# A change to a kernel

A Trainium2 kernel in Tile. Each change is traced through the code before it is run; then its result is given, and at the end why.

## The inputs

From the reference program:

~~~python
kernel_name = 'mk_prb_d1_jaxref_r4_b26716'
_drawn_inputs = setup_inputs
def setup_inputs(seed: int=0):
    np.random.seed(seed)
    _w = jnp.asarray
    def _L0_attn_setup():
        import jax, jax.numpy as jnp
        import numpy as np
        import math
        D_MODEL = 512
        NUM_HEADS = 16
        HEAD_DIM = D_MODEL // NUM_HEADS
        key = jax.random.key(seed)
        k_x, k_wqkv, k_bqkv, k_wo, k_bo = jax.random.split(key, 5)
        B, S = (2, 512)
        scale = 1.0 / math.sqrt(D_MODEL)
        return {'x': jax.random.normal(k_x, (B, S, D_MODEL), dtype=jnp.float32), 'w_qkv': jax.random.normal(k_wqkv, (3 * D_MODEL, D_MODEL), dtype=jnp.float32) * scale, 'b_qkv': jax.random.normal(k_bqkv, (3 * D_MODEL,), dtype=jnp.float32) * 0.01, 'w_out': jax.random.normal(k_wo, (D_MODEL, D_MODEL), dtype=jnp.float32) * scale, 'b_out': jax.random.normal(k_bo, (D_MODEL,), dtype=jnp.float32) * 0.01}
    _L0_attn_in = _L0_attn_setup()
    def _L0_ffn_setup():
        import jax, jax.numpy as jnp
        import numpy as np
        HIDDEN = 512
        INTER = 1408
        B, S = (2, 512)
        def _ternary(key, shape):
            return jax.random.randint(key, shape, -1, 2).astype(jnp.float32)
        key = jax.random.key(seed)
        ks = jax.random.split(key, 7)
        x = jax.random.normal(ks[0], (B, S, HIDDEN), dtype=jnp.float32)
        gate_w = _ternary(ks[1], (INTER, HIDDEN))
        up_w = _ternary(ks[2], (INTER, HIDDEN))
        down_w = _ternary(ks[3], (HIDDEN, INTER))
        gate_s = jax.random.uniform(ks[4], (INTER,), minval=0.01, maxval=0.1, dtype=jnp.float32)
        up_s = jax.random.uniform(ks[5], (INTER,), minval=0.01, maxval=0.1, dtype=jnp.float32)
        down_s = jax.random.uniform(ks[6], (HIDDEN,), minval=0.01, maxval=0.1, dtype=jnp.float32)
        return {'x': x, 'gate_w': gate_w, 'up_w': up_w, 'down_w': down_w, 'gate_s': gate_s, 'up_s': up_s, 'down_s': down_s}
    _L0_ffn_in = _L0_ffn_setup()
    _d = {'L0_attn_x': _L0_attn_in['x'], 'L0_attn_w_qkv': _L0_attn_in['w_qkv'], 'L0_attn_b_qkv': _L0_attn_in['b_qkv'], 'L0_attn_w_out': _L0_attn_in['w_out'], 'L0_attn_b_out': _L0_attn_in['b_out'], 'L0_ffn_gate_w': _L0_ffn_in['gate_w'], 'L0_ffn_up_w': _L0_ffn_in['up_w'], 'L0_ffn_down_w': _L0_ffn_in['down_w'], 'L0_ffn_gate_s': _L0_ffn_in['gate_s'], 'L0_ffn_up_s': _L0_ffn_in['up_s'], 'L0_ffn_down_s': _L0_ffn_in['down_s']}
    _x0 = _d['L0_attn_x']
    _d['L0_attn_x'] = jax.random.normal(jax.random.fold_in(jax.random.key(seed), 1), (16, 512, 512), dtype=_x0.dtype)
    del _x0
    return _d
def setup_inputs(seed=0):
    import zlib
    import numpy as np
    out = dict(_drawn_inputs(seed))
    spreads = {}
    factors = {'L0_attn_b_qkv': 8.0, 'L0_attn_b_out': 8.0}
    for name, (base, spread) in spreads.items():
        noise = np.random.default_rng([zlib.crc32(name.encode()), seed]).standard_normal(out[name].shape)
        drawn = base * np.exp(spread * noise) if base else spread * noise
        out[name] = jnp.asarray(drawn.astype(out[name].dtype))
    for name, factor in factors.items():
        out[name] = (out[name] * factor).astype(out[name].dtype)
    return out
~~~

## The kernel

This version passes the check below.

~~~python
import math
from contextlib import ExitStack
import concourse.bass as bass
import concourse.tile as tile
from concourse import mybir
from concourse.masks import make_identity
from concourse._compat import with_exitstack
F16 = mybir.dt.float16
F32 = mybir.dt.float32
I32 = mybir.dt.int32
AF = mybir.ActivationFunctionType
ALU = mybir.AluOpType
AX = mybir.AxisListType
PSUM = bass.MemoryType.PSUM
NB, S, D = 16, 512, 512
H, HD = 16, 32
I = 1408
P = 128
KC = D // P
IC = I // P
NT = S // P
NG = H // 4
EPS = 1e-5
KROW = 99
def newton_rsqrt(nc, y, v, t):
    yi = y.bitcast(I32)
    nc.vector.tensor_scalar(yi, v.bitcast(I32), 1, None, ALU.logical_shift_right)
    nc.vector.tensor_scalar(yi, yi, -1, 0x5F3759DF, ALU.mult, ALU.add)
    for _ in range(3):
        nc.vector.scalar_tensor_tensor(t, v, -0.5, y, ALU.mult, ALU.mult)
        nc.vector.tensor_tensor(t, t, y, ALU.mult)
        nc.vector.scalar_tensor_tensor(y, t, 1.5, y, ALU.add, ALU.mult)
@with_exitstack
def fast_path(ctx, tc, good, x, wqkvT, bqk, bv, woT, bo, wgT, wuT, wdT, gs, us, dsc, out):
    nc = tc.nc
    pool = lambda name, **kw: ctx.enter_context(tc.tile_pool(name=name, bufs=1, **kw))
    cp = pool("const")
    wk = pool("work")
    pp = pool("psum", space=PSUM)
    def tmp32(name, tag="tmp32", bufs=4):
        return wk.tile([P, 512], F32, tag=tag, name=name, bufs=bufs)
    def tmp16(name):
        return wk.tile([P, 512], F16, tag="tmp16", name=name, bufs=4)
    def mm(name, dt=F32):
        return pp.tile([P, 512], dt, tag="mm", name=name, bufs=3)
    ident = cp.tile([P, P], F32, name="ident")
    make_identity(nc, ident)
    ident16 = cp.tile([P, P], F16, name="ident16")
    nc.vector.tensor_copy(ident16, ident)
    sel = cp.tile([32, 4, P], F16, name="sel")
    sel16 = cp.tile([32, 16], F32, name="sel16")
    nc.vector.tensor_tensor(sel16, ident[0:32, 0:16], ident[0:32, 16:32], ALU.add)
    nc.vector.tensor_copy(
        sel.rearrange("p i (j d) -> p (i j) d", j=4), sel16.unsqueeze(2).to_broadcast([32, 16, 32])
    )
    mask = cp.tile([P, 512], mybir.dt.bfloat16, name="mask")
    nc.gpsimd.memset(mask, 0.0)
    nc.gpsimd.affine_select(
        mask[:, 384:512], mask[:, 384:512], [[-1, P]], ALU.is_ge, -1e30, base=0, channel_multiplier=1
    )
    bqk_c = cp.tile([P, 8], F32, name="bqk_c")
    nc.sync.dma_start(bqk_c, bqk)
    nc.vector.tensor_scalar(bqk_c[:, 0:4], bqk_c[:, 0:4], 16.0 / math.sqrt(HD), None, ALU.mult)
    nc.vector.tensor_scalar(bqk_c[:, 4:8], bqk_c[:, 4:8], 8.0, None, ALU.mult)
    bv_b = cp.tile([P, 512], F32, name="bv_b")
    nc.sync.dma_start(bv_b, bv.partition_broadcast(P))
    nc.vector.tensor_scalar(bv_b, bv_b, 32.0, None, ALU.mult)
    bo_b = cp.tile([P, 512], F32, name="bo_b")
    nc.sync.dma_start(bo_b, bo.partition_broadcast(P))
    ds_b = cp.tile([P, 512], F32, name="ds_b")
    nc.sync.dma_start(ds_b, dsc.partition_broadcast(P))
    flags = cp.tile([P, 48], F32, name="flags")
    vmin = cp.tile([P, NT], F32, name="vmin")
    nc.gpsimd.memset(vmin, 3e38)
    gsus = tmp32("gsus")
    gs_c, us_c = gsus[:, 0:IC], gsus[:, IC : 2 * IC]
    nc.sync.dma_start(gs_c, gs)
    nc.sync.dma_start(us_c, us)
    def absmax(col, src, axis=AX.X):
        nc.vector.tensor_reduce(flags[:, col : col + 1], src, axis, ALU.max, apply_absolute_value=True)
    absmax(42, bqk_c[:, 0:4])
    absmax(43, bqk_c[:, 4:8])
    absmax(44, bv_b)
    absmax(45, gs_c)
    absmax(46, us_c)
    gt_c = cp.tile([P, IC], F32, name="gt_c")
    nc.vector.tensor_scalar(gt_c, gs_c, 2.0 ** -11, None, ALU.mult)
    gu_c = cp.tile([P, IC], F32, name="gu_c")
    nc.vector.scalar_tensor_tensor(gu_c, gs_c, 2.0 ** -17, us_c, ALU.mult, ALU.mult)
    NS = 2
    QSt = [cp.tile([P, 4, 512], F16, name=f"QS{n}") for n in range(NS)]
    KSt = [cp.tile([P, 4, 512], F16, name=f"KS{n}") for n in range(NS)]
    for n in range(NS):
        nc.gpsimd.memset(KSt[n][96:99], 2.0 ** -9)
        nc.gpsimd.memset(KSt[n][96:98], 4.0)
        nc.gpsimd.memset(KSt[n][96:97], 8192.0)
    wq_h = cp.tile([P, KC, 3 * D], F16, name="wq_h")
    wq_l = cp.tile([P, KC, 3 * D], F16, name="wq_l")
    wo_h = cp.tile([P, KC, D], F16, name="wo_h")
    wo_l = cp.tile([P, KC, D], F16, name="wo_l")
    wg = cp.tile([P, KC, I], F16, name="wg")
    wu = cp.tile([P, KC, I], F16, name="wu")
    wd = cp.tile([P, IC, D], F16, name="wd")
    def load_split(src, h, l, name):
        n = src.shape[1]
        t = tmp32(name)
        nc.sync.dma_start(t[:, :n], src)
        nc.scalar.mul(h, t[:, :n], 256.0)
        nc.vector.scalar_tensor_tensor(l, t[:, :n], 256.0, h, ALU.mult, ALU.subtract)
    def load_exact(src, h, col, name):
        n = src.shape[1]
        t = tmp32(name)
        nc.sync.dma_start(t[:, :n], src)
        nc.scalar.copy(h, t[:, :n])
        nc.vector.scalar_tensor_tensor(
            t[:, :n], t[:, :n], 1.0, h, ALU.mult, ALU.not_equal, accum_out=flags[:, col : col + 1]
        )
    def load_wqkv(part):
        for kc in range(KC):
            load_split(
                wqkvT[kc * P : (kc + 1) * P, part * 512 : part * 512 + 512],
                wq_h[:, kc, part * 512 : part * 512 + 512],
                wq_l[:, kc, part * 512 : part * 512 + 512],
                f"wst_{part}_{kc}",
            )
    def load_wo():
        for kc in range(KC):
            load_split(woT[kc * P : (kc + 1) * P, :], wo_h[:, kc, :], wo_l[:, kc, :], f"wo_{kc}")
    def load_gu(c0):
        c1 = min(c0 + 512, I)
        for kc in range(KC):
            load_exact(wgT[kc * P : (kc + 1) * P, c0:c1], wg[:, kc, c0:c1], 3 * kc + c0 // 512, f"wg_{kc}_{c0}")
            load_exact(wuT[kc * P : (kc + 1) * P, c0:c1], wu[:, kc, c0:c1], 12 + 3 * kc + c0 // 512, f"wu_{kc}_{c0}")
    def load_wd():
        for ic in range(IC):
            load_exact(wdT[ic * P : (ic + 1) * P, :], wd[:, ic, :], 24 + ic, f"wd_{ic}")
    events = []
    def at(when, fn, *a):
        events.append((when, len(events), fn, a))
    class Fill:
        def __init__(self):
            self.items, self.total = [], 0.0
        def pe(self, dur, fn, *a):
            self.items.append((dur, fn, a))
            self.total += dur
        def after(self, lag, fn, *a):
            self.items.append((None, fn, a, lag))
        def place(self, t0, length):
            t, k = t0, length / max(self.total, 1e-9)
            for it in self.items:
                if it[0] is None:
                    at(t + it[3], it[1], *it[2])
                else:
                    at(t, it[1], *it[2])
                    t += it[0] * k
    def mm_group(f, ps, ops, piece=4):
        n = len(ops)
        def run(k0, k1):
            for k in range(k0, k1):
                l, r = ops[k]()
                nc.tensor.matmul(ps(), l, r, start=(k == 0), stop=(k == n - 1))
        for k0 in range(0, n, piece):
            k1 = min(k0 + piece, n)
            f.pe(0.2135 * (k1 - k0), run, k0, k1)
    class Lazy:
        def __init__(self, make):
            self.make, self.t = make, None
        def __call__(self):
            if self.t is None:
                self.t = self.make()
            return self.t
    st = [dict() for _ in range(NB)]
    grp = {}
    def ln_load(b):
        s = st[b]
        s["xs"] = []
        for tb in range(NT):
            xc = wk.tile([P, 512], F32, tag="xc", name=f"xc_{b}_{tb}", bufs=4)
            nc.sync.dma_start(xc, x[b, tb * P : (tb + 1) * P, :])
            s["xs"].append(xc)
        s["mv"] = wk.tile([P, NT, 2], F32, tag="mv", name=f"mv_{b}", bufs=2)
        s["bs"] = wk.tile([P, NT, 6], F32, tag="bs", name=f"bs_{b}", bufs=1)
    def ln_stat(b, tb):
        s = st[b]
        nc.vector.bn_stats(s["bs"][:, tb, :], s["xs"][tb])
        nc.vector.bn_aggr(s["mv"][:, tb, :], s["bs"][:, tb, :])
    def ln_rstd(b):
        s = st[b]
        v, y, t = (wk.tile([P, NT], F32, tag="ln_" + n, name=f"ln_{n}_{b}", bufs=1) for n in "vyt")
        nc.vector.tensor_scalar(v, s["mv"][:, :, 1], EPS, 2.0 ** -20, ALU.add, ALU.mult)
        nc.vector.tensor_tensor(vmin, vmin, s["mv"][:, :, 1], ALU.min)
        newton_rsqrt(nc, y, v, t)
        s["rstd"] = y
    def ln_norm(b, tb):
        s = st[b]
        xc = s["xs"][tb]
        nc.vector.tensor_scalar(
            xc, xc, s["mv"][:, tb, 0:1], s["rstd"][:, tb : tb + 1], ALU.subtract, ALU.mult
        )
    def ln_tr(f, b, kc):
        s = st[b]
        ps = Lazy(lambda: mm(f"lnT_{b}_{kc}"))
        def tr():
            if kc == 0:
                s["xh"] = wk.tile([P, KC, 512], F16, tag="xh", name=f"xh_{b}", bufs=2)
                s["xl"] = wk.tile([P, KC, 512], F16, tag="xl", name=f"xl_{b}", bufs=2)
            for tb in range(NT):
                nc.tensor.transpose(
                    ps()[:, tb * P : (tb + 1) * P], s["xs"][tb][:, kc * P : (kc + 1) * P], ident
                )
        f.pe(0.45, tr)
        f.after(0.3, lambda: nc.scalar.copy(s["xh"][:, kc, :], ps()))
        f.after(1.0, lambda: nc.vector.tensor_tensor(s["xl"][:, kc, :], ps(), s["xh"][:, kc, :], ALU.subtract))
    def qk_proj(f, b, g, which):
        s = st[b]
        off = which * 512 + g * P
        nm = f"{b}_{g}_{which}"
        ps = Lazy(lambda: mm("qk_" + nm))
        t = Lazy(lambda: tmp32("qkt_" + nm))
        h = Lazy(lambda: tmp16("qkh_" + nm))
        l = Lazy(lambda: tmp16("qkl_" + nm))
        mm_group(
            f,
            ps,
            [
                (lambda w=w, xx=xx, kc=kc: (w[:, kc, off : off + P], s[xx][:, kc, :]))
                for w, xx in ((wq_h, "xh"), (wq_h, "xl"), (wq_l, "xh"))
                for kc in range(KC)
            ],
        )
        sc = 2.0 ** -14 / math.sqrt(HD) if which == 0 else 2.0 ** -15
        bias = bqk_c[:, 4 * which + g : 4 * which + g + 1]
        f.after(0.3, lambda: nc.scalar.activation(t(), ps(), AF.Identity, bias=bias, scale=sc))
        f.after(1.2, lambda: nc.vector.tensor_copy(h(), t()))
        f.after(1.8, lambda: nc.gpsimd.tensor_tensor(l(), t(), h(), ALU.subtract))
        s[("qk", g, which)] = (h, l)
    def qk_place(b, g):
        slot = (b * NG + g) % NS
        for which in (0, 1):
            h, l = st[b].pop(("qk", g, which))
            dst = (QSt if which == 0 else KSt)[slot]
            order = (h, h, l) if which == 0 else (h, l, h)
            for r, src in enumerate(order):
                nc.sync.dma_start(dst[32 * r : 32 * r + 32], src())
    def v_proj(f, b, tb):
        s = st[b]
        ps = Lazy(lambda: mm(f"v_{b}_{tb}"))
        t = Lazy(lambda: tmp32(f"vt_{b}_{tb}"))
        if tb == 0:
            s["vh"] = Lazy(lambda: wk.tile([P, NT, 512], F16, tag="vh", name=f"vh_{b}", bufs=2))
            s["vl"] = Lazy(lambda: wk.tile([P, NT, 512], F16, tag="vl", name=f"vl_{b}", bufs=2))
        mm_group(
            f,
            ps,
            [
                (lambda w=w, xx=xx, kc=kc: (s[xx][:, kc, tb * P : (tb + 1) * P], w[:, kc, 1024:1536]))
                for xx, w in (("xh", wq_h), ("xh", wq_l), ("xl", wq_h))
                for kc in range(KC)
            ],
        )
        def cast():
            nc.vector.scalar_tensor_tensor(t(), ps(), 2.0 ** -13, bv_b, ALU.mult, ALU.add)
            nc.vector.tensor_copy(s["vh"]()[:, tb, :], t())
        f.after(0.3, cast)
        f.after(
            1.5, lambda: nc.gpsimd.tensor_tensor(s["vl"]()[:, tb, :], t(), s["vh"]()[:, tb, :], ALU.subtract)
        )
    def s1_step(when, b, g, j, i):
        slot = (b * NG + g) % NS
        c = j * 4 + i
        n = (i + 1) * P
        ps = Lazy(lambda: pp.tile([P, 512], F32, tag="s1", name=f"s1_{b}_{g}_{j}_{i}", bufs=2))
        d = grp[(b, g)]
        def score():
            nc.tensor.matmul(
                ps()[:, :n],
                QSt[slot][0:96, j, i * P : (i + 1) * P],
                KSt[slot][0:96, j, 0:n],
                start=True,
                stop=True,
            )
        def rowmax():
            nc.vector.tensor_tensor_reduce(
                ps()[:, :n], ps()[:, :n], mask[:, 512 - n :], -(2.0 ** -7), 3e38, ALU.add, ALU.min,
                d["negm"]()[:, c : c + 1],
            )
        def rowsum():
            nc.scalar.activation(
                ps()[:, :n], ps()[:, :n], AF.Exp, bias=d["negm"]()[:, c : c + 1], scale=-1.0,
                accum_out=d["den"]()[:, c : c + 1],
            )
        at(when, score)
        at(when + 0.35, rowmax)
        at(when + 0.55 + 0.15 + 0.001 * n, rowsum)
    def s1_fin(when, b, g):
        slot = (b * NG + g) % NS
        d = grp[(b, g)]
        nm = f"{b}_{g}"
        pc = Lazy(lambda: wk.tile([P, 80], F16, tag="pc", name="pc_" + nm, bufs=1))
        ps = Lazy(lambda: pp.tile([P, 512], F16, tag="s2", name="mT_" + nm, bufs=2))
        mT = Lazy(lambda: wk.tile([80, P], F16, tag="mT", name="mTs_" + nm, bufs=2))
        def pieces():
            p, negm, den = pc(), d["negm"](), d["den"]()
            r1 = wk.tile([P, 16], F32, tag="r1", name="r1_" + nm, bufs=1)
            r2 = wk.tile([P, 16], F32, tag="r2", name="r2_" + nm, bufs=1)
            rd = wk.tile([P, 16], F32, tag="rd", name="rd_" + nm, bufs=1)
            nc.vector.tensor_scalar(p[:, 32:48], negm, 2.0 ** -6, None, ALU.mult)
            nc.vector.scalar_tensor_tensor(r1, p[:, 32:48], -64.0, negm, ALU.mult, ALU.add)
            nc.vector.tensor_scalar(p[:, 48:64], r1, 32.0, None, ALU.mult)
            nc.vector.scalar_tensor_tensor(r2, p[:, 48:64], -(2.0 ** -5), r1, ALU.mult, ALU.add)
            nc.vector.tensor_scalar(p[:, 64:80], r2, 2.0 ** 16, None, ALU.mult)
            nc.vector.reciprocal(
                rd.rearrange("p (i j) -> p j i", i=4), den.rearrange("p (j i) -> p j i", i=4)
            )
            nc.vector.tensor_scalar(p[:, 0:16], rd, 512.0, None, ALU.mult)
            nc.vector.scalar_tensor_tensor(p[:, 16:32], rd, 512.0, p[:, 0:16], ALU.mult, ALU.subtract)
        def place():
            nc.vector.tensor_copy(mT(), ps()[:80, :P])
            nc.sync.dma_start(QSt[slot][96:99].rearrange("p j (i c) -> p (j i) c", i=4), mT()[32:80])
            d["rT"] = mT()[0:32]
        at(when, pieces)
        at(when + 1.2, lambda: nc.tensor.transpose(ps()[:80, :P], pc(), ident16))
        at(when + 1.5, place)
    def s2_step(when, b, g, kb, js):
        d = grp[(b, g)]
        slot = (b * NG + g) % NS
        nm = f"{b}_{g}_{kb}_{js[0]}"
        n = S - kb * P
        w = n * len(js)
        ps = Lazy(lambda: pp.tile([P, 512], F32, tag="s2", name="s2_" + nm, bufs=2))
        p32 = Lazy(lambda: tmp32("p_" + nm, "p32", 3))
        ph = Lazy(lambda: wk.tile([P, 512], F16, tag="ph", name="ph_" + nm, bufs=7))
        pl = Lazy(lambda: wk.tile([P, 512], F16, tag="pl", name="pl_" + nm, bufs=7))
        def score():
            for u, j in enumerate(js):
                nc.tensor.matmul(
                    ps()[:, u * n : (u + 1) * n],
                    KSt[slot][0:KROW, j, kb * P : (kb + 1) * P],
                    QSt[slot][0:KROW, j, kb * P : 512],
                    start=True,
                    stop=True,
                )
        def causal():
            dg = p32()[:, :w].rearrange("p (u n) -> p u n", n=n)[:, :, 0:P]
            nc.gpsimd.affine_select(
                dg, dg, [[0, len(js)], [1, P]], ALU.is_ge, 0.0, base=0, channel_multiplier=-1
            )
        at(when, score)
        at(when + 0.35, lambda: nc.scalar.activation(p32()[:, :w], ps()[:, :w], AF.Exp, scale=2.0 ** -7))
        at(when + 0.95, causal)
        at(when + 1.5, lambda: nc.scalar.mul(ph()[:, :w], p32()[:, :w], 2.0 ** 15))
        at(
            when + 2.1,
            lambda: nc.vector.scalar_tensor_tensor(
                pl()[:, :w], p32()[:, :w], 2.0 ** 15, ph()[:, :w], ALU.mult, ALU.subtract
            ),
        )
        for u, j in enumerate(js):
            d[("p", kb, j)] = tuple(
                (lambda z=z, u=u: z()[:, u * n : (u + 1) * n]) for z in (ph, pl)
            )
    def av_step(when, b, g, kb):
        d = grp[(b, g)]
        def run(ps_i, vn, pi):
            for j in range(4):
                f = g * P + j * 32
                nc.tensor.matmul(
                    d["av"]()[j * 32 : (j + 1) * 32, kb * P : 512],
                    st[b][vn]()[:, kb, f : f + 32],
                    d[("p", kb, j)][pi](),
                    start=(kb == 0 and ps_i == 0),
                    stop=(kb == 3 and ps_i == 2),
                    skip_group_check=True,
                )
        for ps_i, (vn, pi) in enumerate((("vh", 0), ("vl", 0), ("vh", 1))):
            at(when + 0.3 * ps_i, run, ps_i, vn, pi)
    def av_fin(when, b, g):
        d = grp[(b, g)]
        nm = f"{b}_{g}"
        R = Lazy(lambda: pp.tile([P, 512], F32, tag="s2", name="R_" + nm, bufs=2))
        r = Lazy(lambda: tmp32("Rs_" + nm, "r32", 1))
        oh = Lazy(lambda: wk.tile([P, 512], F16, tag="oh", name="oh_" + nm, bufs=5))
        ol = Lazy(lambda: wk.tile([P, 512], F16, tag="ol", name="ol_" + nm, bufs=5))
        def spread():
            for i in range(4):
                nc.tensor.matmul(R()[:, i * P : (i + 1) * P], sel[:, i, :], d["rT"], start=True, stop=True)
        at(when - 1.3, spread)
        at(when - 0.9, lambda: nc.scalar.copy(r(), R()))
        at(
            when + 0.3,
            lambda: nc.vector.scalar_tensor_tensor(r(), d["av"](), 2.0 ** -24, r(), ALU.mult, ALU.mult),
        )
        at(when + 1.2, lambda: nc.scalar.copy(oh(), r()))
        at(when + 1.9, lambda: nc.gpsimd.tensor_tensor(ol(), r(), oh(), ALU.subtract))
        st[b][("o", g)] = (oh, ol)
    def ffn_chunk(f, b, ic):
        s = st[b]
        nm = f"{b}_{ic}"
        pg = Lazy(lambda: mm("g_" + nm))
        pu = Lazy(lambda: mm("u_" + nm))
        t = Lazy(lambda: tmp32("ft_" + nm))
        hh = Lazy(lambda: wk.tile([P, 512], F16, tag="hh", name="hh_" + nm, bufs=11))
        hl = Lazy(lambda: wk.tile([P, 512], F16, tag="hl", name="hl_" + nm, bufs=11))
        s[("hd", ic)] = (hh, hl)
        ops = lambda w: [
            (lambda xx=xx, kc=kc: (w[:, kc, ic * P : (ic + 1) * P], s[xx][:, kc, :]))
            for kc in range(KC)
            for xx in ("xh", "xl")
        ]
        mm_group(f, pg, ops(wg))
        f.after(0.3, lambda: nc.scalar.activation(t(), pg(), AF.Tanh, scale=gt_c[:, ic : ic + 1]))
        f.after(1.1, lambda: nc.vector.scalar_tensor_tensor(t(), t(), 1.0, pg(), ALU.add, ALU.mult))
        mm_group(f, pu, ops(wu))
        f.after(
            0.3,
            lambda: nc.vector.scalar_tensor_tensor(t(), pu(), gu_c[:, ic : ic + 1], t(), ALU.mult, ALU.mult),
        )
        f.after(1.2, lambda: nc.scalar.copy(hh(), t()))
        f.after(2.0, lambda: nc.gpsimd.tensor_tensor(hl(), t(), hh(), ALU.subtract))
    def down_tile(f, b, tb):
        s = st[b]
        ps = Lazy(lambda: mm(f"dn_{b}_{tb}"))
        xr = Lazy(lambda: wk.tile([P, 512], F32, tag="xr", name=f"xr_{b}_{tb}", bufs=1))
        y = Lazy(lambda: wk.tile([P, 512], F32, tag="y", name=f"y_{b}_{tb}", bufs=4))
        s[("y", tb)] = y
        f.after(0.0, lambda: nc.sync.dma_start(xr(), x[b, tb * P : (tb + 1) * P, :]))
        f.after(2.5, lambda: nc.gpsimd.tensor_tensor(xr(), xr(), bo_b, ALU.add))
        mm_group(
            f,
            ps,
            [
                (lambda ic=ic, u=u: (s[("hd", ic)][u]()[:, tb * P : (tb + 1) * P], wd[:, ic, :]))
                for ic in range(IC)
                for u in range(2)
            ],
        )
        f.after(
            0.3, lambda: nc.vector.scalar_tensor_tensor(y(), ps(), 2.0 ** -4, ds_b, ALU.mult, ALU.mult)
        )
        f.after(1.1, lambda: nc.gpsimd.tensor_tensor(y(), y(), xr(), ALU.add))
    def out_tile(f, b, tb):
        s = st[b]
        ps = Lazy(lambda: mm(f"op_{b}_{tb}"))
        mm_group(
            f,
            ps,
            [
                (lambda g=g, u=u, w=w: (s[("o", g)][u]()[:, tb * P : (tb + 1) * P], w[:, g, :]))
                for g in range(NG)
                for u, w in ((0, wo_h), (0, wo_l), (1, wo_h))
            ],
        )
        f.after(
            0.3,
            lambda: nc.vector.scalar_tensor_tensor(
                s[("y", tb)](), ps(), 2.0 ** -13, s[("y", tb)](), ALU.mult, ALU.add
            ),
        )
        f.after(1.2, lambda: nc.sync.dma_start(out[b, tb * P : (tb + 1) * P, :], s[("y", tb)]()))
    ranges = cp.tile([P, 44], F32, name="ranges")
    rng_src = [(wq_h, kc, 512 * k) for k in range(3) for kc in range(KC)]
    rng_src += [(wo_h, kc, 0) for kc in range(KC)]
    rng_cols = {38: (0, 4), 39: (4, 8), 40: (8, 12), 41: (12, 16)}
    for col, w in ((35, wg), (36, wu), (37, wd)):
        k0 = len(rng_src)
        if w is wd:
            rng_src += [(w, ic, 0) for ic in range(IC)]
        else:
            rng_src += [(w, kc, c0) for kc in range(KC) for c0 in (0, 704)]
        rng_cols[col] = (k0, len(rng_src))
    def weight_range(k):
        w, a, c0 = rng_src[k]
        n = 704 if (w is wg or w is wu) else 512
        nc.vector.tensor_reduce(
            ranges[:, k : k + 1], w[:, a, c0 : c0 + n], AX.X, ALU.max, apply_absolute_value=True
        )
    def count_good():
        for col, (k0, k1) in rng_cols.items():
            nc.vector.tensor_reduce(flags[:, col : col + 1], ranges[:, k0:k1], AX.X, ALU.max)
        nc.vector.tensor_reduce(flags[:, 47:48], vmin, AX.X, ALU.min, negate=True)
        ps = mm("flagT")
        nc.tensor.transpose(ps[:48, :P], flags, ident)
        m = cp.tile([48, 1], F32, name="flag_max")
        nc.vector.tensor_reduce(m, ps[:48, :P], AX.X, ALU.max)
        ps1 = mm("flagR")
        nc.tensor.transpose(ps1[:1, :48], m, ident[:48, :48])
        lim = tmp32("limits")[:1, :144].rearrange("o (k n) -> o k n", k=3)
        lo, hi, ok = lim[:, 0, :], lim[:, 1, :], lim[:, 2, :]
        nc.gpsimd.memset(lo, -3e38)
        nc.gpsimd.memset(lo[:, 38:42], 4.0)
        nc.gpsimd.memset(lo[:, 45:47], 2.0 ** -6)
        nc.gpsimd.memset(hi, 0.0)
        nc.gpsimd.memset(hi[:, 35:38], 1.0)
        nc.gpsimd.memset(hi[:, 38:42], 256.0)
        nc.gpsimd.memset(hi[:, 42:43], 64 * 16.0 / math.sqrt(HD))
        nc.gpsimd.memset(hi[:, 43:44], 64 * 8.0)
        nc.gpsimd.memset(hi[:, 44:45], 64 * 32.0)
        nc.gpsimd.memset(hi[:, 45:47], 0.12)
        nc.gpsimd.memset(hi[:, 47:48], -(2.0 ** -40))
        nc.vector.tensor_tensor(lo, ps1[:1, :48], lo, ALU.is_ge)
        nc.vector.tensor_tensor(hi, ps1[:1, :48], hi, ALU.is_le)
        nc.vector.tensor_tensor(ok, lo, hi, ALU.mult)
        nc.vector.tensor_reduce(lo[:, 0:1], ok, AX.X, ALU.add)
        nc.vector.tensor_copy(good, lo[:, 0:1])
    NSLOT = NB * NG
    start = 0.0
    load_wqkv(0)
    load_wqkv(1)
    def attention_slot(s, t0, T):
        if s + 1 < NSLOT:
            b, g = divmod(s + 1, NG)
            grp[(b, g)] = dict(
                negm=Lazy(lambda: wk.tile([P, 16], F32, tag="negm", name=f"negm_{b}_{g}", bufs=2)),
                den=Lazy(lambda: wk.tile([P, 16], F32, tag="den", name=f"den_{b}_{g}", bufs=2)),
                av=Lazy(lambda: pp.tile([P, 512], F32, tag="av", name=f"av_{b}_{g}", bufs=1)),
            )
            for k in range(16):
                s1_step(t0 + T * 0.84 * k / 16, b, g, k // 4, k % 4)
            s1_fin(t0 + T * 0.84 + 1.2, b, g)
        if s >= 0:
            b, g = divmod(s, NG)
            t = t0 + 2.0
            dt = T * 0.80 / 11
            for kb in range(4):
                per = (1, 1, 2, 4)[kb]
                for j in range(0, 4, per):
                    s2_step(t, b, g, kb, tuple(range(j, j + per)))
                    t += dt
                av_step(t - dt + 3.4, b, g, kb)
            av_fin(t - dt + 4.7, b, g)
            if s + 2 < NSLOT:
                at(t - dt + 0.6, qk_place, *divmod(s + 2, NG))
    def fillers(s):
        f = Fill()
        b, g = divmod(s, NG)
        if s + 2 < NSLOT:
            for which in (0, 1):
                qk_proj(f, *divmod(s + 2, NG), which)
        if g == 1 and b > 0:
            for tb in range(NT):
                out_tile(f, b - 1, tb)
        if g == 1 and b + 1 < NB:
            for kc in range(KC):
                ln_tr(f, b + 1, kc)
        for ic in (range(6), range(6, 8), range(8, IC), ())[g]:
            ffn_chunk(f, b, ic)
        if g == 2 and b + 1 < NB:
            for tb in range(NT):
                v_proj(f, b + 1, tb)
        if g == 3:
            for tb in range(NT):
                down_tile(f, b, tb)
        return f
    ln_load(0)
    for tb in range(NT):
        ln_stat(0, tb)
    ln_rstd(0)
    for tb in range(NT):
        ln_norm(0, tb)
    f = Fill()
    for kc in range(KC):
        ln_tr(f, 0, kc)
    f.pe(1.5, lambda: None)
    for s in (0, 1):
        for which in (0, 1):
            qk_proj(f, 0, s, which)
        f.after(3.5, qk_place, 0, s)
    f.place(-30.0, 14.0)
    at(-25.0, load_wqkv, 2)
    f = Fill()
    for tb in range(NT):
        v_proj(f, 0, tb)
    f.place(-16.0, 15.0)
    for k, c0 in enumerate((0, 512, 1024)):
        at(-15.9 + 4 * k, load_gu, c0)
    at(0.0, load_wd)
    at(5.0, load_wo)
    attention_slot(-1, -16.0, 16.0)
    events.sort(key=lambda e: e[:2])
    for _, _, fn, a in events:
        fn(*a)
    del events[:]
    for s in range(NSLOT):
        b, g = divmod(s, NG)
        f = fillers(s)
        T = f.total + 7.4
        attention_slot(s, start, T)
        f.place(start, T)
        if g == 0 and b + 1 < NB:
            at(start, ln_load, b + 1)
            for tb in range(NT):
                at(start + 8 + 4 * tb, ln_stat, b + 1, tb)
            at(start + 24, ln_rstd, b + 1)
            for tb in range(NT):
                at(start + 26 + 2 * tb, ln_norm, b + 1, tb)
        if s >= 8 and s - 8 < len(rng_src):
            at(start + 0.5 * T, weight_range, s - 8)
        if s == NSLOT - 2:
            at(start, count_good)
        start += T
    f = Fill()
    for tb in range(NT):
        out_tile(f, NB - 1, tb)
    f.place(start + 3.0, 12.0)
    events.sort(key=lambda e: e[:2])
    with tc.manual_schedule(engines={mybir.EngineType.PE}):
        for _, _, fn, a in events:
            fn(*a)
@with_exitstack
def general_path(ctx, tc, x, wqkvT, bqk, bv, woT, bo, wgT, wuT, wdT, gs, us, dsc, out):
    nc = tc.nc
    pool = lambda name, n, **kw: ctx.enter_context(tc.tile_pool(name=name, bufs=n, **kw))
    cp, wk, tp = pool("g_const", 1), pool("g_work", 1), pool("g_tmp", 2)
    pp = pool("g_psum", 2, space=PSUM)
    mm = lambda name: pp.tile([P, 512], F32, tag="mm", name=name)
    ident = cp.tile([P, P], F32, name="g_ident")
    make_identity(nc, ident)
    mask = cp.tile([P, 512], F32, name="g_mask")
    nc.gpsimd.memset(mask, 0.0)
    nc.gpsimd.affine_select(
        mask[:, 384:512], mask[:, 384:512], [[-1, P]], ALU.is_ge, -3e38, base=0, channel_multiplier=1
    )
    wq_s = cp.tile([P, KC, 3 * D], F32, name="g_wq")
    wo_s = cp.tile([P, KC, D], F32, name="g_wo")
    wg_s = cp.tile([P, KC, I], F32, name="g_wg")
    wu_s = cp.tile([P, KC, I], F32, name="g_wu")
    wd_s = cp.tile([P, IC, D], F32, name="g_wd")
    for dst, src in ((wq_s, wqkvT), (wo_s, woT), (wg_s, wgT), (wu_s, wuT), (wd_s, wdT)):
        nc.sync.dma_start(dst, src.rearrange("(k p) f -> p k f", p=P))
    b_c = cp.tile([P, 8], F32, name="g_bqk")
    gs_c = cp.tile([P, IC], F32, name="g_gs")
    us_c = cp.tile([P, IC], F32, name="g_us")
    for dst, src in ((b_c, bqk), (gs_c, gs), (us_c, us)):
        nc.sync.dma_start(dst, src)
    bv_b = cp.tile([P, 512], F32, name="g_bv")
    bo_b = cp.tile([P, 512], F32, name="g_bo")
    ds_b = cp.tile([P, 512], F32, name="g_ds")
    for dst, src in ((bv_b, bv), (bo_b, bo), (ds_b, dsc)):
        nc.sync.dma_start(dst, src.partition_broadcast(P))
    with tc.For_i(0, NB, 1) as b:
        xT = wk.tile([P, KC, 512], F32, name="g_xT")
        qk = wk.tile([P, 8, 512], F32, name="g_qk")
        v = wk.tile([P, NT, 512], F32, name="g_v")
        o = wk.tile([P, KC, 512], F32, name="g_o")
        hd = wk.tile([P, IC, 512], F32, name="g_hd")
        for tb in range(NT):
            xc = tp.tile([P, 512], F32, name=f"g_x{tb}", tag="t")
            nc.sync.dma_start(xc, x[bass.ds(b, 1), tb * P : (tb + 1) * P, :].rearrange("o p f -> (o p) f"))
            bs = tp.tile([P, 6], F32, name=f"g_bs{tb}", tag="bs")
            mv = tp.tile([P, 2], F32, name=f"g_mv{tb}", tag="mv")
            r = tp.tile([P, 3], F32, name=f"g_r{tb}", tag="r")
            nc.vector.bn_stats(bs, xc)
            nc.vector.bn_aggr(mv, bs)
            nc.vector.tensor_scalar(r[:, 0:1], mv[:, 1:2], EPS, None, ALU.add)
            newton_rsqrt(nc, r[:, 1:2], r[:, 0:1], r[:, 2:3])
            nc.vector.tensor_scalar(xc, xc, mv[:, 0:1], r[:, 1:2], ALU.subtract, ALU.mult)
            ps = mm(f"g_tr{tb}")
            for kc in range(KC):
                nc.tensor.transpose(ps[:, kc * P : (kc + 1) * P], xc[:, kc * P : (kc + 1) * P], ident)
            nc.scalar.copy(
                xT[:, :, tb * P : (tb + 1) * P], ps.rearrange("p (k n) -> p k n", k=KC)
            )
        for c in range(8):
            ps = mm(f"g_qk{c}")
            for kc in range(KC):
                nc.tensor.matmul(
                    ps, wq_s[:, kc, c * P : (c + 1) * P], xT[:, kc, :], start=(kc == 0), stop=(kc == KC - 1)
                )
            nc.scalar.activation(qk[:, c, :], ps, AF.Identity, bias=b_c[:, c : c + 1])
        for tb in range(NT):
            ps = mm(f"g_v{tb}")
            for kc in range(KC):
                nc.tensor.matmul(
                    ps,
                    xT[:, kc, tb * P : (tb + 1) * P],
                    wq_s[:, kc, 2 * D : 3 * D],
                    start=(kc == 0),
                    stop=(kc == KC - 1),
                )
            nc.vector.tensor_tensor(v[:, tb, :], ps, bv_b, ALU.add)
        for c in range(KC):
            av = pp.tile([P, 512], F32, tag="av", name=f"g_av{c}")
            for j in range(4):
                rows = slice(32 * j, 32 * j + 32)
                for i in range(NT):
                    n = (i + 1) * P
                    tag = f"{c}_{j}_{i}"
                    ps = mm(f"g_s{tag}")
                    nc.tensor.matmul(
                        ps[:, :n],
                        qk[rows, c, i * P : (i + 1) * P],
                        qk[rows, 4 + c, 0:n],
                        start=True,
                        stop=True,
                        tile_position=(32 * j, 0),
                    )
                    sc = tp.tile([P, 512], F32, tag="t", name=f"g_sc{tag}")
                    m = tp.tile([P, 2], F32, tag="m", name=f"g_m{tag}")
                    nc.vector.scalar_tensor_tensor(
                        sc[:, :n], ps[:, :n], 1.0 / math.sqrt(HD), mask[:, 512 - n :], ALU.mult, ALU.add
                    )
                    nc.vector.tensor_reduce(m[:, 0:1], sc[:, :n], AX.X, ALU.max, negate=True)
                    nc.scalar.activation(
                        sc[:, :n], sc[:, :n], AF.Exp, bias=m[:, 0:1], accum_out=m[:, 1:2]
                    )
                    nc.vector.reciprocal(m[:, 1:2], m[:, 1:2])
                    nc.vector.tensor_scalar(sc[:, :n], sc[:, :n], m[:, 1:2], None, ALU.mult)
                    pt = mm(f"g_pt{tag}")
                    for kb in range(i + 1):
                        nc.tensor.transpose(
                            pt[:, kb * P : (kb + 1) * P], sc[:, kb * P : (kb + 1) * P], ident
                        )
                    pT = tp.tile([P, 512], F32, tag="pT", name=f"g_pT{tag}")
                    nc.scalar.copy(pT[:, :n], pt[:, :n])
                    for kb in range(i + 1):
                        nc.tensor.matmul(
                            av[rows, i * P : (i + 1) * P],
                            v[:, kb, c * P + 32 * j : c * P + 32 * j + 32],
                            pT[:, kb * P : (kb + 1) * P],
                            start=(kb == 0),
                            stop=(kb == i),
                            skip_group_check=True,
                        )
            nc.vector.tensor_copy(o[:, c, :], av)
        for ic in range(IC):
            pss = []
            for nm, w in (("g", wg_s), ("u", wu_s)):
                ps = mm(f"g_f{nm}{ic}")
                for kc in range(KC):
                    nc.tensor.matmul(
                        ps, w[:, kc, ic * P : (ic + 1) * P], xT[:, kc, :], start=(kc == 0), stop=(kc == KC - 1)
                    )
                pss.append(ps)
            t = tp.tile([P, 512], F32, tag="t", name=f"g_t{ic}")
            e = tp.tile([P, 512], F32, tag="pT", name=f"g_e{ic}")
            nc.vector.tensor_scalar(t, pss[0], gs_c[:, ic : ic + 1], 0.5, ALU.mult, ALU.mult)
            nc.scalar.activation(e, t, AF.Tanh)
            nc.vector.scalar_tensor_tensor(t, e, 1.0, t, ALU.add, ALU.mult)
            nc.vector.scalar_tensor_tensor(hd[:, ic, :], pss[1], us_c[:, ic : ic + 1], t, ALU.mult, ALU.mult)
        for tb in range(NT):
            tok = slice(tb * P, (tb + 1) * P)
            ps = mm(f"g_dn{tb}")
            for ic in range(IC):
                nc.tensor.matmul(ps, hd[:, ic, tok], wd_s[:, ic, :], start=(ic == 0), stop=(ic == IC - 1))
            po = mm(f"g_op{tb}")
            for kc in range(KC):
                nc.tensor.matmul(po, o[:, kc, tok], wo_s[:, kc, :], start=(kc == 0), stop=(kc == KC - 1))
            y = tp.tile([P, 512], F32, tag="t", name=f"g_y{tb}")
            xr = tp.tile([P, 512], F32, tag="pT", name=f"g_xr{tb}")
            nc.sync.dma_start(xr, x[bass.ds(b, 1), tok, :].rearrange("o p f -> (o p) f"))
            nc.vector.tensor_tensor(xr, xr, bo_b, ALU.add)
            nc.vector.tensor_tensor(xr, po, xr, ALU.add)
            nc.vector.tensor_tensor(y, ps, ds_b, ALU.mult)
            nc.vector.tensor_tensor(y, y, xr, ALU.add)
            nc.sync.dma_start(out[bass.ds(b, 1), tok, :].rearrange("o p f -> (o p) f"), y)
def _program(tc, a, out):
    nc = tc.nc
    pick = lambda q, bq: (a["x"], a[q], a[bq]) + tuple(
        a[k] for k in ("bv", "woT", "bo", "wgT", "wuT", "wdT", "gs", "us", "dsc")
    )
    with tc.tile_pool(name="flag", bufs=1) as fp:
        good = fp.tile([1, 1], I32, name="good")
        fast_path(tc, good, *pick("wqkvP", "bqkP"), out)
        n = nc.values_load(good, min_val=0, max_val=48)
        with tc.If(n < 48):
            general_path(tc, *pick("wqkvT", "bqk"), out)
def kernel(**inputs):
    import numpy as np
    import concourse.bacc as bacc
    from concourse.bass_utils import run_bass_kernel_spmd
    a = {k.split("_", 1)[1]: np.asarray(v) for k, v in inputs.items()}
    def perm(w):
        qk = w[:1024].reshape(8, 4, 32, -1).swapaxes(1, 2).reshape(1024, -1)
        return np.concatenate([qk, w[1024:].reshape(512, -1)], 0)
    bq = a["attn_b_qkv"]
    feeds = [
        ("x", a["attn_x"]),
        ("wqkvP", perm(a["attn_w_qkv"]).T),
        ("wqkvT", a["attn_w_qkv"].T),
        ("bqkP", perm(bq)[:1024].reshape(8, 128).T),
        ("bqk", bq[:1024].reshape(8, 128).T),
        ("bv", bq[1024:]),
        ("woT", a["attn_w_out"].T),
        ("bo", a["attn_b_out"]),
        ("wgT", a["ffn_gate_w"].T),
        ("wuT", a["ffn_up_w"].T),
        ("wdT", a["ffn_down_w"].T),
        ("gs", a["ffn_gate_s"].reshape(IC, P).T),
        ("us", a["ffn_up_s"].reshape(IC, P).T),
        ("dsc", a["ffn_down_s"]),
    ]
    nc = bacc.Bacc("TRN2", target_bir_lowering=False, num_devices=1)
    arrays, aps = {}, []
    for (name, v) in feeds:
        v = np.ascontiguousarray(v)
        arrays["in_" + name] = v
        aps.append(nc.dram_tensor("in_" + name, v.shape, mybir.dt.from_np(v.dtype), kind="ExternalInput").ap())
    o = nc.dram_tensor("out_0", (NB, S, D), F32, kind="ExternalOutput").ap()
    with tile.TileContext(nc, schedule_with_timeline_sim=True) as tc:
        _program(tc, dict(zip((n for n, _ in feeds), aps)), o)
    r = run_bass_kernel_spmd(nc, [arrays], core_ids=[0])
    return r.results[0]["out_0"]
~~~

## The check

Each version is built for the chip and then run in the instruction-level simulator with its race detector on. The run must end, and the outputs must be finite and agree with the reference within bounds. A version can fail by a data race, a semaphore race, a deadlock, NaN or inf, wrong values, a read of memory that it has not written, or a refusal by the build. The simulator fills memory that was never written with NaN and refuses most reads of bytes that still belong to an earlier tile. Tile gives a tile its slot at its first write; tiles of one tag take their slots in the order in which the code first writes them, while other ready work may be reordered; a deadlock over slots is found when the kernel is built. The race detector takes semaphore waits and drains, with what follows from them, as order. Queue order serves between TensorE's matmuls and transposes, except in the row-tile case below; on another engine it does not order a compute instruction's write after an earlier compute instruction's read, whatever the distance. It also counts as data races, when nothing orders them, two engines on one PSUM bank and 32-partition quadrant, reads included; two matmuls from different row tiles of one tiling mode into one bank and quadrant; and two Pool instructions in which different Q7 cores both read or both write the same 16 partitions, the cores being counted from each operand's start partition. A wait on an engine's compute instruction covers its earlier compute instructions. Most reads of SBUF or PSUM bytes last written under another tensor's name are refused, padding included.

## Change 1, to the kernel above

~~~diff
--- before.py
+++ after.py
@@ -59,34 +59,35 @@
         mask[:, 384:512], mask[:, 384:512], [[-1, P]], ALU.is_ge, -1e30, base=0, channel_multiplier=1
     )
     bqk_c = cp.tile([P, 8], F32, name="bqk_c")
-    nc.sync.dma_start(bqk_c, bqk)
-    nc.vector.tensor_scalar(bqk_c[:, 0:4], bqk_c[:, 0:4], 16.0 / math.sqrt(HD), None, ALU.mult)
-    nc.vector.tensor_scalar(bqk_c[:, 4:8], bqk_c[:, 4:8], 8.0, None, ALU.mult)
     bv_b = cp.tile([P, 512], F32, name="bv_b")
-    nc.sync.dma_start(bv_b, bv.partition_broadcast(P))
-    nc.vector.tensor_scalar(bv_b, bv_b, 32.0, None, ALU.mult)
     bo_b = cp.tile([P, 512], F32, name="bo_b")
-    nc.sync.dma_start(bo_b, bo.partition_broadcast(P))
     ds_b = cp.tile([P, 512], F32, name="ds_b")
-    nc.sync.dma_start(ds_b, dsc.partition_broadcast(P))
+    gt_c = cp.tile([P, IC], F32, name="gt_c")
+    gu_c = cp.tile([P, IC], F32, name="gu_c")
     flags = cp.tile([P, 48], F32, name="flags")
     vmin = cp.tile([P, NT], F32, name="vmin")
     nc.gpsimd.memset(vmin, 3e38)
-    gsus = tmp32("gsus")
-    gs_c, us_c = gsus[:, 0:IC], gsus[:, IC : 2 * IC]
-    nc.sync.dma_start(gs_c, gs)
-    nc.sync.dma_start(us_c, us)
     def absmax(col, src, axis=AX.X):
         nc.vector.tensor_reduce(flags[:, col : col + 1], src, axis, ALU.max, apply_absolute_value=True)
-    absmax(42, bqk_c[:, 0:4])
-    absmax(43, bqk_c[:, 4:8])
-    absmax(44, bv_b)
-    absmax(45, gs_c)
-    absmax(46, us_c)
-    gt_c = cp.tile([P, IC], F32, name="gt_c")
-    nc.vector.tensor_scalar(gt_c, gs_c, 2.0 ** -11, None, ALU.mult)
-    gu_c = cp.tile([P, IC], F32, name="gu_c")
-    nc.vector.scalar_tensor_tensor(gu_c, gs_c, 2.0 ** -17, us_c, ALU.mult, ALU.mult)
+    def small_constants():
+        nc.sync.dma_start(bqk_c, bqk)
+        nc.sync.dma_start(bv_b, bv.partition_broadcast(P))
+        gsus = tmp32("gsus", "r32", 1)
+        gs_c, us_c = gsus[:, 0:IC], gsus[:, IC : 2 * IC]
+        nc.sync.dma_start(gs_c, gs)
+        nc.sync.dma_start(us_c, us)
+        nc.sync.dma_start(bo_b, bo.partition_broadcast(P))
+        nc.sync.dma_start(ds_b, dsc.partition_broadcast(P))
+        nc.vector.tensor_scalar(bqk_c[:, 0:4], bqk_c[:, 0:4], 16.0 / math.sqrt(HD), None, ALU.mult)
+        nc.vector.tensor_scalar(bqk_c[:, 4:8], bqk_c[:, 4:8], 8.0, None, ALU.mult)
+        nc.vector.tensor_scalar(bv_b, bv_b, 32.0, None, ALU.mult)
+        absmax(42, bqk_c[:, 0:4])
+        absmax(43, bqk_c[:, 4:8])
+        absmax(44, bv_b)
+        absmax(45, gs_c)
+        absmax(46, us_c)
+        nc.vector.tensor_scalar(gt_c, gs_c, 2.0 ** -11, None, ALU.mult)
+        nc.vector.scalar_tensor_tensor(gu_c, gs_c, 2.0 ** -17, us_c, ALU.mult, ALU.mult)
     NS = 2
     QSt = [cp.tile([P, 4, 512], F16, name=f"QS{n}") for n in range(NS)]
     KSt = [cp.tile([P, 4, 512], F16, name=f"KS{n}") for n in range(NS)]
@@ -101,39 +102,30 @@
     wg = cp.tile([P, KC, I], F16, name="wg")
     wu = cp.tile([P, KC, I], F16, name="wu")
     wd = cp.tile([P, IC, D], F16, name="wd")
-    def load_split(src, h, l, name):
-        n = src.shape[1]
-        t = tmp32(name)
-        nc.sync.dma_start(t[:, :n], src)
-        nc.scalar.mul(h, t[:, :n], 256.0)
-        nc.vector.scalar_tensor_tensor(l, t[:, :n], 256.0, h, ALU.mult, ALU.subtract)
-    def load_exact(src, h, col, name):
-        n = src.shape[1]
-        t = tmp32(name)
-        nc.sync.dma_start(t[:, :n], src)
-        nc.scalar.copy(h, t[:, :n])
-        nc.vector.scalar_tensor_tensor(
-            t[:, :n], t[:, :n], 1.0, h, ALU.mult, ALU.not_equal, accum_out=flags[:, col : col + 1]
-        )
+    stage_tags = (["tmp32"] * 4 + ["y"] * 4 + ["p32"] * 3 + ["xr"]) * 2
+    stage_bufs = dict(tmp32=4, y=4, p32=3, xr=1)
+    def load_split(src, h, l, name, tag):
+        t = tmp32(name, tag, stage_bufs[tag])
+        nc.sync.dma_start(t, src)
+        nc.scalar.mul(h, t, 256.0)
+        nc.vector.scalar_tensor_tensor(l, t, 256.0, h, ALU.mult, ALU.subtract)
     def load_wqkv(part):
+        cols = slice(part * 512, part * 512 + 512)
         for kc in range(KC):
             load_split(
-                wqkvT[kc * P : (kc + 1) * P, part * 512 : part * 512 + 512],
-                wq_h[:, kc, part * 512 : part * 512 + 512],
-                wq_l[:, kc, part * 512 : part * 512 + 512],
-                f"wst_{part}_{kc}",
+                wqkvT[kc * P : (kc + 1) * P, cols], wq_h[:, kc, cols], wq_l[:, kc, cols], f"wq_{part}_{kc}",
+                stage_tags.pop(0),
             )
-    def load_wo():
-        for kc in range(KC):
-            load_split(woT[kc * P : (kc + 1) * P, :], wo_h[:, kc, :], wo_l[:, kc, :], f"wo_{kc}")
+    def load_wo(kc):
+        load_split(woT[kc * P : (kc + 1) * P, :], wo_h[:, kc, :], wo_l[:, kc, :], f"wo_{kc}", "y")
     def load_gu(c0):
         c1 = min(c0 + 512, I)
-        for kc in range(KC):
-            load_exact(wgT[kc * P : (kc + 1) * P, c0:c1], wg[:, kc, c0:c1], 3 * kc + c0 // 512, f"wg_{kc}_{c0}")
-            load_exact(wuT[kc * P : (kc + 1) * P, c0:c1], wu[:, kc, c0:c1], 12 + 3 * kc + c0 // 512, f"wu_{kc}_{c0}")
-    def load_wd():
-        for ic in range(IC):
-            load_exact(wdT[ic * P : (ic + 1) * P, :], wd[:, ic, :], 24 + ic, f"wd_{ic}")
+        for dst, src in ((wg, wgT), (wu, wuT)):
+            nc.gpsimd.dma_start(dst[:, :, c0:c1], src[:, c0:c1].rearrange("(k p) f -> p k f", p=P))
+    def load_wd(i0, i1):
+        nc.gpsimd.dma_start(
+            wd[:, i0:i1, :], wdT[i0 * P : i1 * P, :].rearrange("(k p) f -> p k f", p=P)
+        )
     events = []
     def at(when, fn, *a):
         events.append((when, len(events), fn, a))
@@ -457,6 +449,20 @@
             ),
         )
         f.after(1.2, lambda: nc.sync.dma_start(out[b, tb * P : (tb + 1) * P, :], s[("y", tb)]()))
+    exact_src = [
+        (w, src, kc, c0, min(512, I - c0))
+        for w, src in ((wg, wgT), (wu, wuT))
+        for kc in range(KC)
+        for c0 in (0, 512, 1024)
+    ] + [(wd, wdT, ic, 0, 512) for ic in range(IC)]
+    def weight_exact(k):
+        w, src, a, c0, n = exact_src[k]
+        t = wk.tile([P, 512], F32, tag="xr", name=f"exact_{k}", bufs=1)
+        nc.sync.dma_start(t[:, :n], src[a * P : (a + 1) * P, c0 : c0 + n])
+        nc.vector.scalar_tensor_tensor(
+            t[:, :n], t[:, :n], 1.0, w[:, a, c0 : c0 + n], ALU.mult, ALU.not_equal,
+            accum_out=flags[:, k : k + 1],
+        )
     ranges = cp.tile([P, 44], F32, name="ranges")
     rng_src = [(wq_h, kc, 512 * k) for k in range(3) for kc in range(KC)]
     rng_src += [(wo_h, kc, 0) for kc in range(KC)]
@@ -503,16 +509,14 @@
         nc.vector.tensor_reduce(lo[:, 0:1], ok, AX.X, ALU.add)
         nc.vector.tensor_copy(good, lo[:, 0:1])
     NSLOT = NB * NG
-    start = 0.0
-    load_wqkv(0)
-    load_wqkv(1)
     def attention_slot(s, t0, T):
         if s + 1 < NSLOT:
             b, g = divmod(s + 1, NG)
+            nm = f"{b}_{g}"
             grp[(b, g)] = dict(
-                negm=Lazy(lambda: wk.tile([P, 16], F32, tag="negm", name=f"negm_{b}_{g}", bufs=2)),
-                den=Lazy(lambda: wk.tile([P, 16], F32, tag="den", name=f"den_{b}_{g}", bufs=2)),
-                av=Lazy(lambda: pp.tile([P, 512], F32, tag="av", name=f"av_{b}_{g}", bufs=1)),
+                negm=Lazy(lambda: wk.tile([P, 16], F32, tag="negm", name="negm_" + nm, bufs=2)),
+                den=Lazy(lambda: wk.tile([P, 16], F32, tag="den", name="den_" + nm, bufs=2)),
+                av=Lazy(lambda: pp.tile([P, 512], F32, tag="av", name="av_" + nm, bufs=1)),
             )
             for k in range(16):
                 s1_step(t0 + T * 0.84 * k / 16, b, g, k // 4, k % 4)
@@ -542,7 +546,7 @@
         if g == 1 and b + 1 < NB:
             for kc in range(KC):
                 ln_tr(f, b + 1, kc)
-        for ic in (range(6), range(6, 8), range(8, IC), ())[g]:
+        for ic in (range(2 if b == 0 else 0, 6), range(6, 8), range(8, IC), ())[g]:
             ffn_chunk(f, b, ic)
         if g == 2 and b + 1 < NB:
             for tb in range(NT):
@@ -552,34 +556,41 @@
                 down_tile(f, b, tb)
         return f
     ln_load(0)
+    load_wqkv(0)
+    load_wqkv(1)
+    small_constants()
     for tb in range(NT):
         ln_stat(0, tb)
     ln_rstd(0)
     for tb in range(NT):
         ln_norm(0, tb)
+    load_wqkv(2)
+    for c0 in (0, 512, 1024):
+        load_gu(c0)
+    for i0 in (0, 4, 8):
+        load_wd(i0, min(i0 + 4, IC))
     f = Fill()
     for kc in range(KC):
         ln_tr(f, 0, kc)
     f.pe(1.5, lambda: None)
-    for s in (0, 1):
-        for which in (0, 1):
-            qk_proj(f, 0, s, which)
-        f.after(3.5, qk_place, 0, s)
-    f.place(-30.0, 14.0)
-    at(-25.0, load_wqkv, 2)
+    for which in (0, 1):
+        qk_proj(f, 0, 0, which)
+    f.after(3.5, qk_place, 0, 0)
+    f.place(0.0, f.total)
+    start = f.total
     f = Fill()
+    for which in (0, 1):
+        qk_proj(f, 0, 1, which)
+    f.after(3.5, qk_place, 0, 1)
     for tb in range(NT):
         v_proj(f, 0, tb)
-    f.place(-16.0, 15.0)
-    for k, c0 in enumerate((0, 512, 1024)):
-        at(-15.9 + 4 * k, load_gu, c0)
-    at(0.0, load_wd)
-    at(5.0, load_wo)
-    attention_slot(-1, -16.0, 16.0)
-    events.sort(key=lambda e: e[:2])
-    for _, _, fn, a in events:
-        fn(*a)
-    del events[:]
+    for ic in range(2):
+        ffn_chunk(f, 0, ic)
+    f.place(start, f.total + 2.3)
+    attention_slot(-1, start + 3.0, f.total + 2.3)
+    start += f.total + 5.3
+    for kc in range(KC):
+        at(start + 10 + 10 * kc, load_wo, kc)
     for s in range(NSLOT):
         b, g = divmod(s, NG)
         f = fillers(s)
@@ -595,6 +606,9 @@
                 at(start + 26 + 2 * tb, ln_norm, b + 1, tb)
         if s >= 8 and s - 8 < len(rng_src):
             at(start + 0.5 * T, weight_range, s - 8)
+        k = s - 8 - s // 4 + 2
+        if s >= 8 and g < 3 and k < len(exact_src):
+            at(start + 0.25 * T, weight_exact, k)
         if s == NSLOT - 2:
             at(start, count_good)
         start += T
~~~

### Trace

1. Inventory of the diff, in order.
 - Constants: `gt_c` and `gu_c` are created earlier. The constant DMAs, scalings and `absmax` calls move into `small_constants()`, and `gsus` moves from tag `tmp32` to tag `r32` (1 slot).
 - Loaders: `load_split` takes a tag from `stage_tags`; `load_wo(kc)` uses tag `y`; `load_gu` and `load_wd` become casting DMAs from `nc.gpsimd`; `load_exact` goes.
 - New `exact_src` and `weight_exact(k)`: tag `xr`, accumulating into `flags[:, k]`.
 - `attention_slot`: names are formed from `nm`.
 - `fillers`: for b=0, g=0 the range becomes `range(2, 6)`.
 - Prologue: new times, one event list, all of it under the PE manual schedule. `load_wo` gets events at `start + 10 + 10 * kc`.
 - Main loop: `weight_exact` gets events at `start + 0.25 * T`.

2. Constants. Do reads of `gt_c`, `gu_c`, `bqk_c` and `bv_b` still follow their writes? `small_constants()` runs directly, before any event runs, so every `qk_proj`, `v_proj` and `ffn_chunk` reader is traced later. `gsus` columns 0:11 and 11:22 are both loaded by DMA before `absmax(45, ...)` and the `gt_c` line. The next `r32` tile is `Rs_0_0`, far later, and the release of `gsus` has no dependence on PE. This is in order.

3. Stage tags. The list is (4 `tmp32`, 4 `y`, 3 `p32`, 1 `xr`) twice, so 24 entries. Three `load_wqkv` calls pop 12: part 0 takes the `tmp32` four, part 1 the `y` four, part 2 `p32` three times and `xr` once. Each gets a fresh slot. Shapes are [128, 512] fp32, equal to the other users of those tags, with equal `bufs`. No space is added.

4. Casting DMAs. `wgT` is fp32 and `wg` is F16. The Trainium skill's DMA page ties a cast during DMA to the software path issued from GpSimd, which is where `nc.gpsimd.dma_start` puts it. Does the rearrange step partitions in a later dim on the SBUF side? The rearrange `(k p) f -> p k f` is on the DRAM source, while `dst[:, :, c0:c1]` keeps partitions in dim 0. Widths are 512, 512, 384. `load_wd` takes 0:4, 4:8, 8:11. All 1408 columns and all 11 chunks are written before any event. Each DMA has 128 × 4 rows at most, a modest descriptor count.

5. `weight_exact` coverage. `exact_src` has 12 + 12 + 11 = 35 entries. With k = s - 8 - s//4 + 2: s=8 gives 0, s=9 gives 1, s=10 gives 2, s=11 is skipped, s=12 gives 3. Middle: s=32 gives 18. Last: s=53 gives 45 - 13 + 2 = 34, with g=1. Columns 0 to 34 are all written before `count_good` at s=62. The final chunk of each weight row has n = 384, inside 1408.

6. The `xr` tag (1 slot). `down_tile` uses it only at g=3, and `weight_exact` only at g<3. A slot ends 7.4 units of slack beyond its nominal PE work, and the exact check starts a quarter of the way into the next slot. The previous `xr` reader is traced before that. No interleaving.

7. `load_wo` on tag `y`. Four tiles, each released by `scalar.mul` and a vector op. `y` for b=0 is first written at g=3, well after `start + 40`. The first matmul reader of `wo_h` is `out_tile(0, ...)` in slot 5. In order.

8. Prologue, first Fill. Four `ln_tr` at 0.45 make 1.8, then 1.5, so projections begin at 3.3. The last `xh` copy is at 1.8 + 0.3 = 2.1 and the last `xl` subtract at 2.8, both before their readers (3.3 and 4.154). Two projections of 12 matmuls take 2 × 2.562 = 5.124, giving `f.total` = 8.424, and `f.place(0.0, f.total)` has factor 1.
 `f.after(3.5, qk_place, 0, 0)` is the last item, so it lands at 8.424 + 3.5 = 11.924. Its sources `h()` and `l()` are written at or before 8.424 + 1.8 = 10.224.

9. When is the first reader of `QSt[0]`? `start = f.total` = 8.424, and `attention_slot(-1, start + 3.0, f.total + 2.3)` uses t0 = 11.424. For s = -1 the target is (b, g) = (0, 0), with `slot = (b * NG + g) % NS` = 0. `s1_step(t0 + T * 0.84 * k / 16, ...)` with k=0 puts `at(when, score)` at 11.424.
 The second Fill totals 5.124 + 10.248 + 6.832 = 22.204, so T = 24.504 and k=1 comes at 12.71.
 The list is sorted by `e[:2]`, time first. The score at 11.424 is therefore traced 0.5 before `qk_place(0, 0)` at 11.924, whatever the fill length: both hang on the same 8.424, with +3.0 against +3.5.

10. Does anything else write those bytes first? The score reads `QSt[0][0:96, 0, 0:128]` and `KSt[0][0:96, 0, 0:128]`. The memsets touch only `KSt[n][96:99]`. `QSt` has no memset, and `place` in `s1_fin` writes only rows 96:99, later. The sole writers of rows 0:96 are the DMAs in `qk_place`. So the first score has no earlier writer and gets no read-after-write edge; the later DMAs would instead be ordered after it. In the earlier version that placement fell near -30 + 8.7 + 3.5 = -17.8, ahead of the attention start at -16, so this order is new.

11. Remaining places. s1 steps k=1 to 15 follow the placement. `qk_place(0, 1)` falls at 8.424 + 5.124 × 1.1036 + 3.5 = 17.58, before slot 0 reads buffer 1. Chunks 0 and 1 for b=0 are built once, in the prologue, and chunks 2 to 5 in slot 0, so `hd` is complete. `mm` keeps 3 slots, and the releases on scalar and vector need no later PE instruction.

12. Weighing. One fault, certain on every schedule: the first score matmul reads `QSt[0]` and `KSt[0]` rows 0:96 before anything has written them. The forecast is a read of never-written memory. A refusal at build time over a tile read before its first write, or NaN in row statistics, would be the same fault seen elsewhere.

Verdict before the run: it reads memory that it has not written, or goes out of bounds (chance of passing: 4 in 100).

### Result

The version read memory that it had not written, or went out of bounds.

~~~text
RuntimeError: Attempt to read data for sbuf tensor QS0_93 (id: 20) accessed memory that's uninitialized
~~~

## Trying a fix

Steps 9 and 10 found this fault: the message's `QS0_93` is `QSt[0]`, read by the score at 11.424 before `qk_place(0, 0)` at 11.924. The repair must put the placement between step 8's 10.224 and that score; a lag of 2.5 does so.

~~~diff
--- before.py
+++ after.py
@@ -576,5 +576,5 @@
     for which in (0, 1):
         qk_proj(f, 0, 0, which)
-    f.after(3.5, qk_place, 0, 0)
+    f.after(2.5, qk_place, 0, 0)
     f.place(0.0, f.total)
     start = f.total
~~~

The placement now falls at 8.424 + 2.5 = 10.924, after the last `l()` subtract at 10.224 and before the first score at 11.424, so Tile sees all six DMAs as the score's earlier writers. `qk_place(0, 1)` stays ahead of its readers in slot 0. No tile or space is added, and the four `tmp16` slots are released earlier in the trace. The remaining risk is a fault in the rearranged prologue that the first one hid. Chance of passing: 87 in 100.

The patched version passed the check.

The run confirms that the 2.5 lag cures the fault: the score is now traced after its operands are placed. The patched version was not run on a chip. One lag changes, no wait beyond the data's own is added, and no part of the change is given up. The margin of 0.5 still hangs on two separate constants, 2.5 and 3.0. `qk_place(0, 1)` needs no such mend.

## Why change 1 failed

The order comes from the code: `events.sort(key=lambda e: e[:2])` fixes the order in which Tile is shown the calls, and a dependence is drawn only on an access already traced. A read issued first cannot wait for a later write. Before the change the separate prologue times protected these lines.

A chip would be harmed too (not run): the row maximum and denominator for j = 0, i = 0 of group (0, 0) would come from stale bytes.

The trace in hindsight. The forecast was right, and by the real cause. Step 9 decided it, and step 10 completed it by ruling out any other writer. Recounted: 22.204, 24.504, 12.71, 17.58 and -17.8 all hold, as do the `exact_src` indices 0, 18 and 34.

The result settles step 12's doubt about how the fault would show: a simulator refusal of uninitialized bytes, not a build refusal or NaN. The patched version, which changes only the lag of `qk_place(0, 0)`, leaves the casting DMAs, stage tags and `xr` sharing as steps 3 to 7 closed them, and it passed with them in place.

To carry over. When a change retimes an event list that the code sorts by time, compare the time of each read of a shared buffer with the time of the write whose data it needs, at every reuse of the buffer. A lag after a placed Fill and an offset from the same base must be compared as numbers, since the sort makes that order the program order Tile sees.
